# A change to a kernel

A Trainium2 kernel in raw Bass. Each change is traced through the code before it is run; then its result is given, and at the end why.

## The inputs

From the reference program:

~~~python
kernel_name = 'mk_decoder_preln_d1_seqx_r4_457c2c'
~~~

The reference program's inputs, by name, type and shape:

~~~text
x: float32 [4, 512, 512]
itok_BxS_13_99985: int32 [4, 512]
ctx_2048: float32 [4, 512, 512]
L0_attn_w_qkv: float32 [512, 6144]
L0_attn_w_gates: float32 [512, 16]
L0_attn_w_out: float32 [2048, 512]
L0_ffn_gate_w: float32 [8, 512]
L0_ffn_expert_gate: float32 [8, 352, 512]
L0_ffn_expert_up: float32 [8, 352, 512]
L0_ffn_expert_down: float32 [8, 512, 352]
L0_ffn_shared_gate: float32 [704, 512]
L0_ffn_shared_up: float32 [704, 512]
L0_ffn_shared_down: float32 [512, 704]
~~~

## The kernel

This version passes the check below. Parts that the changes do not touch are left out, as marked.

~~~python
from contextlib import ExitStack
import concourse.bass as bass
from concourse import mybir
F32 = mybir.dt.float32
F32R = mybir.dt.float32r
ALU = mybir.AluOpType
ACT = mybir.ActivationFunctionType
P = 128
BATCH, SEQ, D = 4, 512, 512
T = BATCH * SEQ
KC = D // P
TILES = T // P
TB = SEQ // P
HEADS, DH = 16, 128
SOFTCAP = 50.0
SCALE = DH ** -0.5
EPS = 1e-5
PCOLS = sum(SEQ - P * j for j in range(TB))
# ... lines 19 to 28 stand in the diff
IC = -(-INNER // P)
SC = -(-SHARED // P)
GROUPS = HEADS // TB
U = HEADS * BATCH
CT_COLS = TOKEN_EXPERTS * KC * D
SH_UP_COLS, SH_DOWN_COLS = KC * 2 * SHARED, SC * D
UP, DOWN = KC * 2 * INNER, IC * D
EXP_AT = CT_COLS + SH_UP_COLS + SH_DOWN_COLS
# ... lines 37 to 39 left out
def build(nc, x, token_ids, wqk_in, wv_in, wgates, wo_in, pre, router, out):
    with ExitStack() as ctx:
        I32, U32 = mybir.dt.int32, mybir.dt.uint32
# ... lines 43 to 55 left out
        bank = [ctx.enter_context(nc.psum_tensor(f"bank{i}", [P, 512], F32)) for i in range(8)]
        sb = Region(SBUF0)
# ... lines 58 to 60 left out
        ones = sb("ones", [P, P])
        neghalf = sb("neghalf", [P, TB])
        iota = sb("iota", [P, ETILES])
        stats = sb("stats", [P, TB, 6])
        meanvar = sb("meanvar", [P, TB, 2])
        vareps = sb("vareps", [P, TB])
# ... lines 67 to 73 stand in the diff
        ids_e = sb("ids_e", [P, ETILES], U32)
        expert_x = sb("expert_x", [P, XTILES], I32)
# ... lines 76 to 78 left out
        expert_end = sb("expert_end", [P, EXPERTS], I32)
        router_w = sb("router_w", [P, KC, EXPERTS])
        rows = sb("rows", [P, TB, D])
# ... lines 82 to 87 left out
        sb = Region(first_region)
# ... lines 89 to 91 left out
        sb = Region(weights_at)
        expert_w = sb("expert_w", [P, 2, 2 * (UP + DOWN)], F32R)
        second_region = weights_at + 4 * 2 * (UP + DOWN)
        sb = Region(second_region)
# ... lines 96 to 107 left out
        NE = EXPERTS * TILES
# ... lines 109 to 112 left out
                    sb(f"{name}_{n}", [P, NE]) for n in ("chosen", "running", "ahead", "places", "above", "restart"))
# ... lines 114 to 116 left out
                self.full, self.upto, self.base = (sb(f"{name}_{n}", [P, EXPERTS]) for n in ("full", "upto", "base"))
        by_router = Routing("by_router", routing_at)
        sb = by_router.region
        x3T = sb("x3T", [P, 2, D])
        logits = sb("logits", [P, NE])
# ... lines 122 to 132 left out
        def x3(t):
            return x3_early[:, t, :] if t < PT else x3_late[:, t - PT, :]
        sb = Region(second_region)
# ... lines 136 to 143 left out
        wo = sb("wo", [P, 2, 2, D], F32R)
        wo_hi, wo_lo = wo[:, :, 0], wo[:, :, 1]
        o_hi = sb("o_hi", [P, 2, SEQ], F32R)
        o_lo = sb("o_lo", [P, 2, SEQ], F32R)
# ... lines 148 to 153 stand in the diff
        p_hi = sb("p_hi", [P, PCOLS], F32R)
        p_lo = sb("p_lo", [P, PCOLS], F32R)
        assert sb.at <= raw_at
        v_odd = sb("v_odd", [P, 2, TB, D], F32R)
# ... lines 158 to 169 left out
        assert sb_pre.at <= sb.at
        meta_fill = Region(first_region + 4 * 2 * CT_COLS)("meta_fill", [P, P, 2])
        zeros = sb("zeros", [P, D])
        assert sb.at <= nc.sbuf_usable_end
        wqk_parts = nc.dram_tensor("wqk_parts", (HEADS, 2, P, 2 * KC * DH), F32, kind="Internal").ap()
# ... lines 175 to 181 stand in the diff
        names = """x_tile0 x_tile1 x_tile2 x_tile3 x_loaded const_ready ln_eps ln_rstd xn_ready xr_ready x3_ready xnT_ready xnT_hi_done xnT_lo_done
        wg_loaded wg_hi_done wg_split gateT_ready gateT_copied gate_ready gate_exp
# ... lines 184 to 196 left out
        S = {n: sem(n) for n in names.split()}
        scat = [S[f"scat{i}"] for i in range(TB)]
        gath = [S[f"gath{i}"] for i in range(PT)]
        XT, AT, YB = 4, 5, 7
        LOGITS_STEP, ROUTE_STEP, META_STEP = 4, 6, 12
        ZTILES = 4
# ... lines 203 to 210 left out
        def by_twos(engine, step, start, stop):
            if start % 2:
                step(start // 2, 1)
                start += 1
            with engine.Fori(start // 2, stop // 2) as i:
                step(i, 0)
                step(i, 1)
            if stop % 2:
                step(stop // 2, 0)
# ... lines 220 to 251 left out
        def _(sp):
# ... lines 253 to 258 left out
            def load_half(c, h, done):
                sp.dma_start(plain(wqk[:, c, :, :, :].rearrange("p l k n -> p (l k n)")), wqk_parts[h, c]).then_inc(S[done], 16)
# ... lines 261 to 265 left out
            def load_ct(e):
                sp.dma_start(plain(store[:, e, :, :, :].rearrange("p l k n -> p l (k n)")), pre_parts[:, :, e * KC * D:(e + 1) * KC * D]).then_inc(S["ct_loaded"], 16)
# ... lines 268 to 280 left out
            for b in range(1, BATCH):
                sp.dma_start(resid[:, TB * b:TB * b + TB, :], xv[:, TB * b:TB * b + TB, :]).then_inc(S["x_loaded"], 16)
            sp.dma_start(router_w[:, :, :], router).then_inc(S["router_loaded"], 16)
# ... lines 284 to 290 stand in the diff
                    if u - 1 == HEADS:
                        sp.wait_ge(S["wo_stored"], 16 * HEADS)
# ... lines 293 to 330 left out
                if 2 <= u < 2 + len(fills):
                    rows_of, done, at = fills[u - 2]
# ... lines 333 to 337 left out
                if u == U - 2 * TB:
                    sp.wait_ge(S["pre_stored"], 16 * CT_JOBS)
                    sp.wait_ge(S["k_ready"], HEADS * (BATCH - 1))
                    load_ct(0)
                if u == U - TB:
                    sp.wait_ge(S["vt_ready"], U)
                    load_ct(3)
# ... lines 345 to 361 stand in the diff
                n = NSTEPS[ph]
                for g in (n - 2, n - 1):
# ... lines 364 to 381 stand in the diff
            def load_expert(e):
                at = EXP_AT + e * (UP + DOWN)
# ... lines 384 to 387 left out
                for part, used, lo, n in (("up", "e_xT_ready", 0, UP), ("down", "e_aT_ready", UP, DOWN)):
                    if e:
                        sp.wait_ge(S[f"{part}_loaded"], 16 * e)
                    if e >= 2:
                        sp.wait_ge(S[used], tiles_before + 1)
                    sp.dma_start(plain(expert_w[:, e % 2, 2 * lo:2 * lo + 2 * n].rearrange("p (l n) -> p l n", l=2)),
                                 pre_parts[:, :, at + lo:at + lo + n]).then_inc(S[f"{part}_loaded"], 16)
# ... lines 395 to 414 left out
        def _(pool):
# ... lines 416 to 420 left out
            def rsqrt(n):
                pool.wait_ge(S["ln_eps"], n + 1)
                nc.gpsimd.tensor_tensor(rstd[:, :], vareps[:, :], neghalf[:, :], ALU.pow).then_inc(S["ln_rstd"], 1)
            def low(raw, hi, lo, hi_done, n, done):
                pool.wait_ge(S[hi_done], n)
                nc.gpsimd.tensor_tensor(lo, raw, hi.bitcast(F32), ALU.subtract).then_inc(S[done], 1)
# ... lines 427 to 442 left out
            nc.gpsimd.memset(ones[:, :], 1.0).then_inc(S["const_ready"], 1)
            nc.gpsimd.iota(iota[:, :], [[1, ETILES]], base=0, channel_multiplier=0, allow_small_or_imprecise_dtypes=True).then_inc(S["const_ready"], 1)
            nc.gpsimd.memset(zeros[:, :], 0.0).then_inc(S["zeros_ready"], 1)
            nc.gpsimd.memset(meta_fill[:, :, 1], 0.0).then_inc(S["zeros_ready"], 1)
            nc.gpsimd.iota(meta_fill[:, :, 0], [[1, P]], base=T, channel_multiplier=0, allow_small_or_imprecise_dtypes=True).then_inc(S["zeros_ready"], 1)
            for c in range(TOPK):
                nc.gpsimd.iota(meta_src[:, :, c, 0], [[P, TILES]], base=0, channel_multiplier=1, allow_small_or_imprecise_dtypes=True).then_inc(S["zeros_ready"], 1)
# ... lines 450 to 455 left out
            def mask(u):
                pool.wait_ge(S["exp_done"], u + 1)
                for diagonal in (probs[:, 0:2 * SEQ].rearrange("p (a c) -> p a c", a=2)[:, :, 0:P],
                                 probs[:, POFF[3]:POFF[3] + 2 * P].rearrange("p (a c) -> p a c", a=2)):
                    nc.gpsimd.tensor_tensor(diagonal, diagonal, causal[:, :, :], ALU.mult).then_inc(S["masked"], 1)
            def sum_keys(u, masked=None):
# ... lines 462 to 464 left out
                nc.gpsimd.tensor_tensor(key_sums[:, P:], probs[:, P:SEQ], probs[:, POFF[1]:POFF[1] + SEQ - P], ALU.add).then_inc(S["sums_step"], 1)
                pool.wait_ge(S["sums_step"], 2 * u + 1)
                nc.gpsimd.tensor_tensor(key_sums[:, 2 * P:], key_sums[:, 2 * P:], probs[:, POFF[2]:POFF[2] + 2 * P], ALU.add).then_inc(S["sums_step"], 1)
                pool.wait_ge(S["sums_step"], 2 * u + 2)
# ... lines 469 to 475 stand in the diff
                if u:
                    mask(u - 1)
# ... lines 478 to 487 left out
                    low_v(u // TB + 1, 1)
                if 0 <= u - PRE_SLOT < PRE_JOBS:
# ... lines 490 to 496 stand in the diff
                if b and h == LN_X + 1 or b + 1 < BATCH and h == LN_IN + 1:
                    rsqrt(ln)
                    ln += 1
            last = U - 1
            for i, (at, n) in enumerate(((0, P), (POFF[1], P), (POFF[3], P), (POFF[2], P))):
                pool.wait_ge(S["exp_done"], last + 1 + (0, 1, 1, 2)[i])
                nc.gpsimd.tensor_tensor(probs[:, at:at + n], probs[:, at:at + n], causal[:, 0, :], ALU.mult).then_inc(S["masked"], 1)
# ... lines 504 to 508 left out
            for i in range(TB):
                pool.wait_ge(scat[i], 16 * BATCH)
            pieces = [(to[:, k:k + n, :], part, first + k * to.shape[2]) for to, part, first, n in (
                (sh_up_hi, 0, CT_COLS, 1), (sh_up_lo, 1, CT_COLS, 1),
                (sh_down_hi, 0, CT_COLS + SH_UP_COLS, SC // 2), (sh_down_lo, 1, CT_COLS + SH_UP_COLS, SC // 2)) for k in range(0, to.shape[1], n)]
            pool.wait_ge(S["pre_stored"], 16 * PRE_JOBS)
            for n, (to, part, first) in enumerate(pieces):
# ... lines 516 to 532 stand in the diff
            for t in range(TILES):
                for c in range(TOPK):
                    if t:
                        pool.wait_ge(S[f"meta_sent{c}"], 16 * t)
                    nc.gpsimd.indirect_dma_start(meta, bass.IndirectOffsetOnAxis(slot_e[c][:, t:t + 1], 0), meta_src[:, t, c, :], None).then_inc(S[f"meta_sent{c}"], 16)
            def gather(g):
# ... lines 539 to 542 left out
                nc.gpsimd.indirect_dma_start(rows[:, g % 2, :], None, x3_rows, bass.IndirectOffsetOnAxis(ids_e[:, g:g + 1], 0)).then_inc(S[f"e_row{g % 2}"], 16)
            def add_rows(g):
# ... lines 545 to 547 left out
                nc.gpsimd.indirect_dma_start(out, bass.IndirectOffsetOnAxis(ids_e[:, g:g + 1], 0), rows[:, 2 + g % 2, :], None, compute_op=ALU.add).then_inc(S["e_added"], 16)
# ... lines 549 to 560 left out
        def _(act):
# ... lines 562 to 584 left out
            def xnT_high(t, of):
# ... lines 586 to 589 left out
                nc.scalar.activation(xnT[b % 2][0][:, :, i * P:i * P + P], bank[of][:, :].rearrange("p (k n) -> p k n", k=KC), ACT.Copy).then_inc(S["xnT_hi_done"], 1)
            def v_high(n, of):
# ... lines 592 to 595 left out
                nc.scalar.activation(v_of[g % 2][0][:, t, :], bank[of][:, :], ACT.Copy).then_inc(S["v_hi_done"], 1)
# ... lines 597 to 691 left out
            def step(ph, i, j, first=False, last=False, wait=True, following=None):
                g = 2 * i + j
                W, H = WIDTH[ph], HALVES[ph]
                act.wait_ge(S[f"{ph}_up"], g + 1)
                if not first:
                    act.wait_ge(S[f"{ph}_aT_ready"], g)
                for half in range(H):
                    nc.scalar.activation(act_sb[:, half * W:half * W + W], bank[2 * half][:, 0:W], ACT.Silu).then_inc(S[f"{ph}_silu"], 1)
                if following:
                    xT_high(following, 0)
                elif not last:
                    xT_high(ph, g + 1)
                if not first and ph != "s":
                    y_copy(ph, i - 1 + j, 1 - j, wait)
                if ph == "s" and not first:
                    act.wait_ge(S["s_y"], g)
                if ph == "e" and first:
                    act.wait_ge(S["s_y"], TILES)
                aT_high(ph, g)
            def feed_forward(ph, begun=False):
# ... lines 712 to 714 left out
                step(ph, 0, 0, first=True)
                step(ph, 0, 1, wait=False)
                step(ph, 1, 0, wait=False)
                by_twos(act, lambda i, j: step(ph, i, j), 3, n - 1)
                step(ph, (n - 1) // 2, (n - 1) % 2, last=True)
                y_copy(ph, (n - 1) // 2, (n - 1) % 2)
# ... lines 721 to 737 stand in the diff
            by_twos(act, lambda i, j: step("s", i, j), LOGITS_STEP + 1, TILES - 1)
            step("s", TILES // 2 - 1, 1, last=True, following="e")
            feed_forward("e", begun=True)
        @block.vector
        def _(dve):
            steps = [0]
            def link(instruction):
                steps[0] += 1
                instruction.then_inc(S["step"], 1)
                dve.wait_ge(S["step"], steps[0])
            def ln_stats(n, t):
                link(nc.vector.bn_stats(stats[:, t % TB, :], resid[:, t, :]))
            def ln_eps(n):
# ... lines 751 to 753 left out
                nc.vector.tensor_scalar(vareps[:, :], meanvar[:, :, 1], EPS, None, ALU.add).then_inc(S["ln_eps"], 1)
            def ln_apply(n, t, target, done):
                dve.wait_ge(S["ln_rstd"], n + 1)
                i = t % TB
                nc.vector.tensor_scalar(target, resid[:, t, :], meanvar[:, i, 0:1], rstd[:, i:i + 1],
                                        ALU.subtract, ALU.mult).then_inc(S[done], 1)
            def count(w, prefix, prefix_done):
                n = NE
                running, ahead, restart = w.running, w.ahead, w.restart
                by = lambda a: a[:, 0:n].rearrange("p (e t) -> p e t", e=EXPERTS)
                link(nc.vector.memset(restart[:, 0:n], 1.0))
                link(nc.vector.memset(by(restart)[:, :, 0], 0.0))
# ... lines 766 to 772 stand in the diff
                link(nc.vector.tensor_scalar(places[:, 0:TILES], iota[:, 0:TILES], float(P), None, ALU.mult))
# ... lines 774 to 787 stand in the diff
                experts, n = EXPERTS, NE
                by = lambda a: a[:, 0:n].rearrange("p (e t) -> p e t", e=experts)
                dve.wait_ge(prefix_done, 1)
                link(nc.vector.tensor_tensor(by(w.places), by(w.ahead), w.base[:, 0:experts].unsqueeze(2).to_broadcast([P, experts, TILES]), ALU.add))
                for one, slot in choices:
                    link(nc.vector.tensor_tensor(w.above[:, 0:n], w.places[:, 0:n], one[:, 0:n], ALU.mult))
                    link(nc.vector.tensor_reduce(w.slot_f[:, :], w.above[:, 0:n].rearrange("p (e t) -> p t e", e=experts), mybir.AxisListType.X, ALU.add))
                    link(nc.vector.tensor_copy(slot[:, :], w.slot_f[:, :]))
            def route_tiles(w, tiles, tile_expert):
                experts = EXPERTS
                owners = w.tile_of[:, 0:tiles, 0:experts - 1]
                link(nc.vector.tensor_tensor(owners, iota[:, 0:tiles].unsqueeze(2).to_broadcast([P, tiles, experts - 1]),
                                             w.upto[:, 0:experts - 1].unsqueeze(1).to_broadcast([P, tiles, experts - 1]), ALU.is_ge))
                link(nc.vector.tensor_reduce(w.tile_f[:, 0:tiles], owners, mybir.AxisListType.X, ALU.add))
                link(nc.vector.tensor_copy(tile_expert[:, :], w.tile_f[:, 0:tiles]))
            def by_ids():
                dve.wait_ge(S["ids_loaded"], 16)
                dve.wait_ge(S["const_ready"], 9)
                link(nc.vector.memset(ids_ge[:, 0, :], 1.0))
                link(nc.vector.memset(ids_ge[:, TOKEN_EXPERTS, :], 0.0))
# ... lines 808 to 831 stand in the diff
                hi, lo = (a[:, :, i * P:i * P + P] for a in xnT[b % 2])
                nc.vector.tensor_tensor(lo, bank[of][:, :].rearrange("p (k n) -> p k n", k=KC), hi.bitcast(F32), ALU.subtract).then_inc(S["xnT_lo_done"], 1)
            def v_low(n, of):
                g, t = divmod(n, TB)
                dve.wait_ge(S["v_hi_done"], n + 1)
                hi, lo = (a[:, t, :] for a in v_of[g % 2])
                nc.vector.tensor_tensor(lo, bank[of][:, :], hi.bitcast(F32), ALU.subtract).then_inc(S["v_lo_done"], 1)
            def lo_part(lo, ps, hi, hi_done, done, n):
                dve.wait_ge(S[hi_done], n)
                nc.vector.tensor_tensor(lo, ps, hi.bitcast(F32), ALU.subtract).then_inc(S[done], 1)
            def y_add(u, i, of=7):
# ... lines 843 to 845 left out
                nc.vector.scalar_tensor_tensor(out=row, in0=bank[of][:, :], scalar=factor[:, u % 2, i:i + 1], in1=row,
                                               op0=ALU.mult, op1=ALU.add).then_inc(S["y_added"], 1)
            def p_part(u):
# ... lines 849 to 852 left out
                nc.vector.tensor_tensor(p_lo[:, :], probs[:, :], p_hi[:, :].bitcast(F32), ALU.subtract).then_inc(S["p_lo_done"], 1)
            def p_last():
                u = U - 1
                dve.wait_ge(S["pv_ready"], u)
                for i, (lo, n) in enumerate(LAST_PARTS):
                    dve.wait_ge(S["masked"], 2 * u + (1, 3, 4)[i])
                    link(nc.vector.tensor_copy(p_hi[:, lo:lo + n], probs[:, lo:lo + n]))
                    nc.vector.tensor_tensor(p_lo[:, lo:lo + n], probs[:, lo:lo + n], p_hi[:, lo:lo + n].bitcast(F32), ALU.subtract).then_inc(S["p_lo_done"], 1)
            def o_low(u):
                lo_part(o_lo[:, u % 2, :], bank[5][:, :], o_hi[:, u % 2, :], "o_hi_done", "o_lo_done", u + 1)
            def y_factors(u):
                b, h = divmod(u, HEADS)
                dve.wait_ge(S["sum_ready"], u + 1)
                nc.vector.tensor_reduce(denom[:, 0, :], bank[6][:, :].rearrange("p (t k) -> p t k", t=TB), mybir.AxisListType.X, ALU.add).then_inc(S["den_summed"], 1)
# ... lines 867 to 869 left out
            def gate_plus(b):
                dve.wait_ge(S["gate_exp"], b + 1)
                of = gate_den[:, TB * b:TB * b + TB, :]
# ... lines 873 to 884 left out
            for u in range(U):
# ... lines 886 to 911 left out
                if b + 1 < BATCH and LN_IN <= h < LN_IN + 2:
                    if h == LN_IN:
                        dve.wait_ge(S["x_loaded"], 16 * (BATCH - 1))
# ... lines 915 to 923 left out
                if b and LN_X + 2 <= h < LN_X + 4:
                    for i in range(2 * (h - LN_X - 2), 2 * (h - LN_X - 2) + 2):
                        if b > 1:
                            dve.wait_ge(scat[i], 16 * (b - 1))
# ... lines 928 to 935 left out
                if u % TB == 0 and g < GROUPS:
                    for k in range(KC // 2, KC):
                        dve.wait_ge(S["wv_hi_done"], KC * g + k + 1)
                        nc.vector.tensor_tensor(wv_lo[:, k, :], wv_raw[:, k, :], wv_hi[:, k, :].bitcast(F32), ALU.subtract).then_inc(S["wv_split_dve"], 1)
# ... lines 940 to 947 left out
            def ln_apply_x():
                for i in range(TB):
                    dve.wait_ge(scat[i], 16 * (BATCH - 1))
                    ln_apply(ln, TB * (BATCH - 1) + i, xrows[:, i, :], "xr_ready")
            def weights_ready(part, g):
                loads = dve.value_load(loads_e[0:1, g:g + 1], min_val=16, max_val=16 * EXPERTS)
                dve.wait_ge(S[part], loads)
            def xT_low(ph, g):
                if ph == "e":
                    weights_ready("up_loaded", g)
                dve.wait_ge(S[f"{ph}_xT_hi"], g + 1)
                nc.vector.tensor_tensor(xT_lo[:, :, :], bank[XT][:, :].rearrange("p (k n) -> p k n", k=KC), xT_hi[:, :, :].bitcast(F32), ALU.subtract).then_inc(S[f"{ph}_xT_lo"], 1)
            def copy_row(t, j):
                source = x3(t) if isinstance(t, int) else x3_late[:, bass.ds(t - PT, 1), :].rearrange("p a d -> p (a d)")
                nc.vector.tensor_copy(rows[:, j, :], source).then_inc(S["s_row"], 1)
            def shared_add(t):
                dve.wait_ge(S["s_y"], t + 1)
                row = resid[:, bass.ds(t, 1), :].rearrange("p a d -> p (a d)")
                nc.vector.tensor_tensor(row, bank[YB][:, :], row, ALU.add).then_inc(S["s_y_out"], 1)
            def step(ph, g, j=0, first=False, last=False, rows_left=True, following=None):
                W, H = WIDTH[ph], HALVES[ph]
                for i in range(H):
                    dve.wait_ge(S[f"{ph}_silu"], H * g + i + 1)
                    part = act_sb[:, i * W:i * W + W]
                    if ph == "e":
                        nc.vector.scalar_tensor_tensor(out=part, in0=bank[1][:, 0:W], scalar=meta_all[:, g, 1:2], in1=part, op0=ALU.mult, op1=ALU.mult).then_inc(S["e_act"], 1)
                    else:
                        nc.vector.tensor_tensor(part, part, bank[2 * i + (ph != "x")][:, 0:W], ALU.mult).then_inc(S[f"{ph}_act"], 1)
                if ph == "e" and first:
                    shared_add(TILES - 1)
                if following:
                    xT_low(following, 0)
                elif not last:
                    xT_low(ph, g + 1)
                    if ph == "s" and rows_left:
                        copy_row(g + 2, j)
                if ph == "s" and not first:
                    shared_add(g - 1)
                if ph == "e":
                    weights_ready("down_loaded", g)
                parts = aT_parts(ph)
                for c0, c1 in parts:
                    w = chunk(ph, c0)[1]
                    read = sum(p[0] // KC <= c0 // KC for p in parts)
                    dve.wait_ge(S[f"{ph}_aT_hi"], len(parts) * g + read)
                    nc.vector.tensor_tensor(aT_lo[0:w, c0:c1, :], aT_bank(ph, c0, c1, w), aT_hi[0:w, c0:c1, :].bitcast(F32), ALU.subtract).then_inc(S[f"{ph}_aT_lo"], 1)
            def add_x(t):
                dve.wait_ge(gath[t % PT], 16 * (t // PT) + 16)
                row = resid[:, t, :]
                nc.vector.tensor_tensor(row, row, x3(t), ALU.add).then_inc(S["x_added"], 1)
            def stats_3(t):
                dve.wait_ge(S["x_added"], t + 1)
                ln_stats(2 * BATCH + t // TB, t)
                if t % TB == TB - 1:
                    ln_eps(2 * BATCH + t // TB)
            def apply_3(b):
                for i in range(TB):
                    ln_apply(2 * BATCH + b, TB * b + i, x3(TB * b + i), "x3_ready")
# ... lines 1006 to 1010 left out
            step("x", 0, first=True)
            ln_stats_x()
            step("x", 1)
# ... lines 1014 to 1051 stand in the diff
            nc.vector.tensor_tensor(by_expert, by_expert, over(row_max[:, :]), ALU.subtract).then_inc(S["minus_max"], 1)
            step("s", LOGITS_STEP, LOGITS_STEP % 2)
            dve.wait_ge(S["exp_router"], 1)
            link(nc.vector.tensor_reduce(row_sum[:, :], by_expert, mybir.AxisListType.X, ALU.add))
            link(nc.vector.reciprocal(row_sum[:, :], row_sum[:, :]))
            link(nc.vector.tensor_tensor(by_expert, by_expert, over(row_sum[:, :]), ALU.mult))
# ... lines 1058 to 1079 left out
            nc.vector.tensor_tensor(by_router.chosen[:, :], choice[0][:, :], choice[1][:, :], ALU.add).then_inc(S["chosen_ready"], 1)
# ... lines 1081 to 1083 left out
            dve.wait_ge(S["prefix_read"], 1)
# ... lines 1085 to 1090 left out
            owners, tile_f = by_router.tile_of[:, :, :], by_router.tile_f
            link(nc.vector.tensor_reduce(tile_f[:, :], owners[:, :, 0::2], mybir.AxisListType.X, ALU.add))
            link(nc.vector.tensor_reduce(odd_f[:, :], owners[:, :, 1::2], mybir.AxisListType.X, ALU.add))
            nc.vector.tensor_tensor(place_e[:, :], tile_f[:, :], odd_f[:, :], ALU.subtract).then_inc(S["route_e_done"], 1)
# ... lines 1095 to 1104 left out
        def _(pe):
            def count_ahead(chosen, to, n):
                pe.wait_ge(S["chosen_ready"], n)
                nc.tensor.matmul(to[:, 0:NE], earlier[:, :], chosen[:, :], start=True, stop=True)
                nc.tensor.matmul(to[:, NE:2 * NE], ones[:, :], chosen[:, :], start=True, stop=True).then_inc(S["prefix_ready"], 1)
# ... lines 1110 to 1176 left out
            def sum_probs(u):
# ... lines 1178 to 1180 left out
                for i in range(TB):
                    of = key_sums if i else probs
# ... lines 1183 to 1188 left out
            def output_in_turn(u, i):
                if u == 0 and i == 0:
                    pe.wait_ge(S["prefix_read"], 1)
# ... lines 1192 to 1319 left out
            pe.wait_ge(S["ct_loaded"], 16 * TOKEN_EXPERTS)
# ... lines 1321 to 1328 left out
            by_twos(pe, x_step, 2, XTILES - 1)
            x_step((XTILES - 1) // 2, (XTILES - 1) % 2, last=True)
            down("x", XTILES - 1, *matrix(XTILES - 1), True)
            def transpose_x3(t):
                pe.wait_ge(S["x3_ready"], t + 1)
                if t >= 2:
                    pe.wait_ge(S["x3_copied"], t - 1)
# ... lines 1336 to 1354 stand in the diff
            def s_step(i, j, first=False, last=False, second=True):
                g = 2 * i + j
                up("s", g, shared, first)
                if not last:
                    transpose_rows("s", i + j, 1 - j)
                if not first:
# ... lines 1361 to 1372 stand in the diff
            count_ahead(by_router.chosen, bank[YB], 2)
            pe.wait_ge(S["prefix_e_read"], 1)
            by_twos(pe, s_step, ROUTE_STEP, TILES - 1)
            def place(g):
                return pe.value_load(place_e[0:1, bass.ds(g, 1)], min_val=0, max_val=1)
            def e_up(g, p, first=False):
                products = [[lambda k, at=part + c * INNER: expert_w[:, bass.ds(p, 1), at + 2 * INNER * k:at + 2 * INNER * k + INNER].rearrange("p a n -> p (a n)")
                             for part in (0, UP)] for c in range(2)]
# ... lines 1381 to 1444 left out
~~~

## The check

Each version is built for the chip and then run in the instruction-level simulator with its race detector on. The run must end, and the outputs must be finite and agree with the reference within bounds. A version can fail by a data race, a semaphore race, a deadlock, NaN or inf, wrong values, a read of memory that it has not written, or a refusal by the build. The simulator fills memory that was never written with NaN and refuses most reads of bytes that still belong to an earlier tile.

## Change 1, to the kernel above

~~~diff
--- before.py
+++ after.py
@@ -19,10 +19,11 @@
 POFF = {0: 0, 1: SEQ, 3: 2 * SEQ - P, 2: 2 * SEQ}
 VOCAB, TOKEN_EXPERTS = 25000, 4
 IDS_PER_EXPERT = VOCAB // TOKEN_EXPERTS
-PARTS = 2
-PT = TILES // PARTS
-XPART = PT + TOKEN_EXPERTS - 1
-XTILES = PARTS * XPART
+PT = TILES // 2
+XTILES = TILES + TOKEN_EXPERTS - 1
+XBEFORE = (TILES - TB) - (TOKEN_EXPERTS - 1)
+XEARLY = TILES - TB + TOKEN_EXPERTS
+CLASSES = 3 * TOKEN_EXPERTS
 EXPERTS, TOPK, INNER = 8, 2, 352
 SHARED = 2 * INNER
 ETILES = TOPK * T // P + EXPERTS - 1
@@ -67,7 +68,6 @@
         rstd = sb("rstd", [P, TB])
         ids = sb("ids", [P, TILES], I32)
         slot_x = sb("slot_x", [P, TILES], U32)
-        slot_part = sb("slot_part", [P, TILES], U32)
         slot_e = [sb(f"slot_e{c}", [P, TILES], U32) for c in range(TOPK)]
         meta_src = sb("meta_src", [P, TILES, TOPK, 2])
         meta_all = sb("meta_all", [P, ETILES, 2])
@@ -148,6 +148,10 @@
         q_hi, q_lo, k_hi, k_lo = (sb(n, [P, SEQ], F32R) for n in ("q_hi", "q_lo", "k_hi", "k_lo"))
         by_id = Routing("by_id", sb.at)
         ids_ge = by_id.region("ids_ge", [P, TOKEN_EXPERTS + 1, TILES])
+        class_len, class_end, class_base = (by_id.region(f"class_{n}", [P, CLASSES]) for n in ("len", "end", "base"))
+        whole, past_first, past_second, step_first, step_second = (
+            by_id.region(n, [P, TOKEN_EXPERTS]) for n in ("whole", "past_first", "past_second", "step_first", "step_second"))
+        class_of = by_id.region("class_of", [P, XTILES, CLASSES - 1])
         xrows = sb("xrows", [P, TB, D])
         assert by_id.region.at <= sb.at
         probs = sb("probs", [P, PCOLS])
@@ -175,7 +179,7 @@
         wo_parts = nc.dram_tensor("wo_parts", (HEADS, P, 2 * D), F32, kind="Internal").ap()
         wv_parts = nc.dram_tensor("wv_parts", (GROUPS, P, 2 * KC * D), F32, kind="Internal").ap()
         pre_parts = nc.dram_tensor("pre_parts", (P, 2, PRE_COLS), F32, kind="Internal").ap()
-        xs = [nc.dram_tensor(f"xs{part}", (XPART * P, D), F32, kind="Internal").ap() for part in range(PARTS)]
+        xs = nc.dram_tensor("xs", (XTILES * P, D), F32, kind="Internal").ap()
         xs_out = nc.dram_tensor("xs_out", (XTILES * P, D), F32, kind="Internal").ap()
         x3_rows = nc.dram_tensor("x3_rows", (T + P, D), F32, kind="Internal").ap()
         meta = nc.dram_tensor("meta", (ETILES * P, 2), F32, kind="Internal").ap()
@@ -284,7 +288,7 @@
             def fill(rows_of, done, at, tiles):
                 sp.dma_start(rows_of.rearrange("(t p) d -> p t d", p=P)[:, at:at + tiles, :],
                              zeros[:, :].unsqueeze(1).to_broadcast([P, tiles, D])).then_inc(S[done], 16)
-            fills = [(xs[part], "zero_filled_x", at) for part in range(PARTS) for at in range(0, XPART, ZTILES)]
+            fills = [(xs, "zero_filled_x", at) for at in range(0, XTILES, ZTILES)]
             sp.wait_ge(S["zeros_ready"], 5)
             for u in range(U):
                 if u > HEADS:
@@ -345,17 +349,17 @@
                 if u == U - TB + 1:
                     sp.wait_ge(S["pv_ready"], U - TB)
                     load_ct(1)
-            sp.wait_ge(S["zero_filled_x"], 16 * PARTS * -(-XPART // ZTILES))
+            sp.wait_ge(S["zero_filled_x"], 16 * len(fills))
             def load_row(ph, source, g, j):
                 sp.dma_start(rows[:, j, :], source[bass.ds(g * P, P)]).then_inc(S[f"{ph}_row{j}"], 16)
             def store_y(ph, target, g, j):
                 sp.wait_ge(S[f"{ph}_y_out"], g + 1)
                 sp.dma_start(target[bass.ds(g * P, P)], rows[:, 2 + j, :]).then_inc(S[f"{ph}_y_stored{j}"], 16)
-            def step(ph, source, target, i, j, first=False, load=True, source_at=0):
+            def step(ph, source, target, i, j, first=False, load=True):
                 g = 2 * i + j
                 if load:
                     sp.wait_ge(S[f"{ph}_xT_ready"], g + 1)
-                    load_row(ph, source, g + 2 - source_at, j)
+                    load_row(ph, source, g + 2, j)
                 if not first:
                     store_y(ph, target, g - 1, 1 - j)
             def last_steps(ph, source, target):
@@ -364,18 +368,18 @@
                     step(ph, source, target, g // 2, g % 2, load=False)
                 store_y(ph, target, n - 1, (n - 1) % 2)
             for i in range(TB):
-                sp.wait_ge(scat[i], 16 * BATCH // PARTS)
-            load_row("x", xs[0], 0, 0)
-            load_row("x", xs[0], 1, 1)
+                sp.wait_ge(scat[i], 16 * (BATCH - 1))
+            load_row("x", xs, 0, 0)
+            load_row("x", xs, 1, 1)
             sp.wait_ge(S["k_ready"], U)
             load_ct(2)
             load_wo(U - 1)
-            step("x", xs[0], xs_out, 0, 0, True)
-            by_twos(sp, lambda i, j: step("x", xs[0], xs_out, i, j), 1, XPART - 2)
+            step("x", xs, xs_out, 0, 0, True)
+            by_twos(sp, lambda i, j: step("x", xs, xs_out, i, j), 1, XBEFORE - 2)
             for i in range(TB):
                 sp.wait_ge(scat[i], 16 * BATCH)
-            by_twos(sp, lambda i, j: step("x", xs[1], xs_out, i, j, source_at=XPART), XPART - 2, XTILES - 2)
-            last_steps("x", xs[1], xs_out)
+            by_twos(sp, lambda i, j: step("x", xs, xs_out, i, j), XBEFORE - 2, XTILES - 2)
+            last_steps("x", xs, xs_out)
             def store_x3(t):
                 sp.wait_ge(S["x3_ready"], t + 1)
                 sp.dma_start(x3_rows[t * P:(t + 1) * P], x3(t)).then_inc(S["x3_stored"], 16)
@@ -469,7 +473,7 @@
                 nc.gpsimd.tensor_tensor(key_sums[:, 3 * P:], key_sums[:, 3 * P:], probs[:, POFF[3]:POFF[3] + P], ALU.add).then_inc(S["sums_done"], 1)
             def scatter_x(b, i):
                 pool.wait_ge(S["xr_ready"], TB * b + i + 1)
-                nc.gpsimd.indirect_dma_start(xs[b * PARTS // BATCH], bass.IndirectOffsetOnAxis(slot_part[:, TB * b + i:TB * b + i + 1], 0), xrows[:, i, :], None).then_inc(scat[i], 16)
+                nc.gpsimd.indirect_dma_start(xs, bass.IndirectOffsetOnAxis(slot_x[:, TB * b + i:TB * b + i + 1], 0), xrows[:, i, :], None).then_inc(scat[i], 16)
             ln = 1
             for u in range(U):
                 b, h = divmod(u, HEADS)
@@ -490,7 +494,7 @@
                     low_pre(u - PRE_SLOT)
                 if b and LN_X + 3 <= h < LN_X + 5:
                     if b == 1 and h == LN_X + 3:
-                        pool.wait_ge(S["zero_filled_x"], 16 * PARTS * -(-XPART // ZTILES))
+                        pool.wait_ge(S["zero_filled_x"], 16 * -(-XTILES // ZTILES))
                         pool.wait_ge(S["route_x_done"], 1)
                     for i in range(2 * (h - LN_X - 3), 2 * (h - LN_X - 3) + 2):
                         scatter_x(b - 1, i)
@@ -516,17 +520,26 @@
                 pool.wait_ge(S["x_xT_ready"], n + 2)
                 flat = plain(to.rearrange("p k n -> p (k n)"))
                 nc.gpsimd.dma_start(flat, pre_parts[:, part, first:first + flat.shape[1]]).then_inc(S["sh_loaded"], 16)
-            for part in range(PARTS):
-                tiles = XPART * (part + 1)
-                for j in range(2):
-                    pool.wait_ge(S[f"x_y_stored{j}"], 16 * ((tiles + 1 - j) // 2))
-                for i in range(PT):
-                    t = PT * part + i
-                    if i >= 2:
-                        pool.wait_ge(gath[i - 2], 16 * (part + 1))
-                    nc.gpsimd.indirect_dma_start(x3(t), None, xs_out[0:tiles * P, :], bass.IndirectOffsetOnAxis(slot_x[:, t:t + 1], 0)).then_inc(gath[i], 16)
-                for b in range(BATCH // PARTS):
-                    rsqrt(2 * BATCH + BATCH // PARTS * part + b)
+            def gather_x(t):
+                if t >= 2:
+                    pool.wait_ge(gath[(t - 2) % PT], 16 * ((t - 2) // PT) + 16)
+                tiles = XEARLY if t < PT else XTILES
+                nc.gpsimd.indirect_dma_start(x3(t), None, xs_out[0:tiles * P, :], bass.IndirectOffsetOnAxis(slot_x[:, t:t + 1], 0)).then_inc(gath[t % PT], 16)
+            for j in range(2):
+                pool.wait_ge(S[f"x_y_stored{j}"], 16 * len(range(j, XEARLY, 2)))
+            for t in range(TB + 1):
+                gather_x(t)
+            rsqrt(2 * BATCH)
+            for t in range(TB + 1, PT):
+                gather_x(t)
+            for j in range(2):
+                pool.wait_ge(S[f"x_y_stored{j}"], 16 * len(range(j, XTILES, 2)))
+            gather_x(PT)
+            rsqrt(2 * BATCH + 1)
+            for t in range(PT + 1, TILES):
+                gather_x(t)
+            for b in range(2, BATCH):
+                rsqrt(2 * BATCH + b)
             pool.wait_ge(S["zeros_ready"], 5)
             pool.wait_ge(S["meta_filled"], 16)
             pool.wait_ge(S["route_e_done"], 1)
@@ -721,17 +734,16 @@
             xT_high("x", 0)
             o_part(U - 1)
             feed_forward("x", begun=True)
-            def copy_x3T(part):
-                for t in range(PT * part, PT * part + PT):
+            def copy_x3T():
+                for t in range(TILES):
                     act.wait_ge(S["x3_T"], t + 1)
                     if t >= 2:
                         act.wait_ge(S["logits_ready"], t - 1)
                     nc.scalar.activation(x3T[:, t % 2, :], bank[t % 2][:, :], ACT.Copy).then_inc(S["x3_copied"], 1)
-            copy_x3T(0)
             xT_high("s", 0)
             step("s", 0, 0, first=True)
             by_twos(act, lambda i, j: step("s", i, j), 1, LOGITS_STEP)
-            copy_x3T(1)
+            copy_x3T()
             step("s", LOGITS_STEP // 2, 0)
             act.wait_ge(S["minus_max"], 1)
             nc.scalar.activation(logits[:, :], logits[:, :], ACT.Exp).then_inc(S["exp_router"], 1)
@@ -766,7 +778,7 @@
                 link(nc.vector.tensor_tensor_scan(running[:, 0:n], restart[:, 0:n], prefix[:, n:2 * n], 0.0, ALU.mult, ALU.add))
                 link(nc.vector.tensor_tensor(ahead[:, 0:n], running[:, 0:n], prefix[:, n:2 * n], ALU.subtract))
                 nc.vector.tensor_tensor(ahead[:, 0:n], ahead[:, 0:n], prefix[:, 0:n], ALU.add).then_inc(prefix_done, 1)
-            def route_ends(w, part_end=None):
+            def route_ends(w):
                 experts, n = EXPERTS, NE
                 running, places, above, full, upto, base = w.running, w.places, w.above, w.full, w.upto, w.base
                 by = lambda a: a[:, 0:n].rearrange("p (e t) -> p e t", e=experts)
@@ -774,14 +786,8 @@
                 link(nc.vector.tensor_tensor(by(above), by(running)[:, :, TILES - 1].unsqueeze(2).to_broadcast([P, experts, TILES]),
                                              places[:, 0:TILES].unsqueeze(1).to_broadcast([P, experts, TILES]), ALU.is_gt))
                 link(nc.vector.tensor_reduce(full[:, 0:experts], by(above), mybir.AxisListType.X, ALU.add))
-                if not part_end:
-                    link(nc.vector.tensor_scalar(full[:, :], full[:, :], 1.0, None, ALU.max))
+                link(nc.vector.tensor_scalar(full[:, :], full[:, :], 1.0, None, ALU.max))
                 link(nc.vector.tensor_tensor_scan(upto[:, 0:experts], ones[:, 0:experts], full[:, 0:experts], 0.0, ALU.mult, ALU.add))
-                if part_end:
-                    last = slice(experts // 2 - 1, experts // 2)
-                    link(nc.vector.tensor_scalar(base[:, last], upto[:, last], -1.0, float(part_end), ALU.mult, ALU.add))
-                    link(nc.vector.tensor_tensor(full[:, last], full[:, last], base[:, last], ALU.add))
-                    link(nc.vector.tensor_tensor_scan(upto[:, 0:experts], ones[:, 0:experts], full[:, 0:experts], 0.0, ALU.mult, ALU.add))
                 link(nc.vector.tensor_tensor(base[:, 0:experts], upto[:, 0:experts], full[:, 0:experts], ALU.subtract))
                 link(nc.vector.tensor_scalar(base[:, 0:experts], base[:, 0:experts], float(P), None, ALU.mult))
             def route_slots(w, choices, prefix_done):
@@ -808,24 +814,70 @@
                 for e in range(1, TOKEN_EXPERTS):
                     link(nc.vector.tensor_scalar(ids_ge[:, e, :], ids[:, :], float(e * IDS_PER_EXPERT), None, ALU.is_ge))
                 link(nc.vector.memset(by_id.chosen[:, :], 0.0))
-                for part in range(PARTS):
-                    of = slice(PT * part, PT * part + PT)
-                    chosen = by_id.chosen[:, :].rearrange("p (e t) -> p e t", t=TILES)[:, TOKEN_EXPERTS * part:TOKEN_EXPERTS * (part + 1), of]
-                    done = nc.vector.tensor_tensor(chosen, ids_ge[:, 0:TOKEN_EXPERTS, of], ids_ge[:, 1:, of], ALU.subtract)
-                done.then_inc(S["chosen_ready"], 1)
+                chosen = by_id.chosen[:, :].rearrange("p (e t) -> p e t", t=TILES)[:, 0:TOKEN_EXPERTS, :]
+                nc.vector.tensor_tensor(chosen, ids_ge[:, 0:TOKEN_EXPERTS, :], ids_ge[:, 1:, :], ALU.subtract).then_inc(S["chosen_ready"], 1)
+            def per_expert(a):
+                return a.unsqueeze(2).to_broadcast([P, TOKEN_EXPERTS, TILES])
+            def classes_x():
+                E4 = TOKEN_EXPERTS
+                by = lambda a: a[:, 0:E4 * TILES].rearrange("p (e t) -> p e t", e=E4)
+                w, places = by_id, by_id.places[:, 0:TILES]
+                each = lambda a: a.unsqueeze(1).to_broadcast([P, E4, TILES])
+                link(nc.vector.tensor_scalar(places, iota[:, 0:TILES], float(P), None, ALU.mult))
+                link(nc.vector.tensor_tensor(by(w.above), per_expert(by(w.running)[:, :, TILES - 1]), each(places), ALU.is_gt))
+                link(nc.vector.tensor_reduce(w.full[:, 0:E4], by(w.above), mybir.AxisListType.X, ALU.add))
+                link(nc.vector.tensor_scalar(places, places, float(P - 1), None, ALU.add))
+                link(nc.vector.tensor_tensor(by(w.above), per_expert(by(w.running)[:, :, TILES - TB - 1]), each(places), ALU.is_gt))
+                link(nc.vector.tensor_reduce(class_len[:, 0:E4], by(w.above), mybir.AxisListType.X, ALU.add))
+                link(nc.vector.tensor_tensor(class_len[:, E4:2 * E4], w.full[:, 0:E4], class_len[:, 0:E4], ALU.is_gt))
+                link(nc.vector.tensor_tensor(class_len[:, 2 * E4:], w.full[:, 0:E4], class_len[:, 0:E4], ALU.subtract))
+                link(nc.vector.tensor_tensor(class_len[:, 2 * E4:], class_len[:, 2 * E4:], class_len[:, E4:2 * E4], ALU.subtract))
+            def class_places():
+                E4 = TOKEN_EXPERTS
+                link(nc.vector.tensor_tensor_scan(class_end[:, :], ones[:, 0:CLASSES], class_len[:, :], 0.0, ALU.mult, ALU.add))
+                link(nc.vector.tensor_tensor(class_base[:, :], class_end[:, :], class_len[:, :], ALU.subtract))
+                link(nc.vector.tensor_scalar(class_base[:, :], class_base[:, :], float(P), None, ALU.mult))
+                link(nc.vector.tensor_scalar(past_first[:, :], class_len[:, 0:E4], float(P), None, ALU.mult))
+                link(nc.vector.tensor_scalar(past_second[:, :], past_first[:, :], float(P), None, ALU.add))
+                link(nc.vector.tensor_tensor(step_first[:, :], class_base[:, E4:2 * E4], past_first[:, :], ALU.subtract))
+                link(nc.vector.tensor_tensor(step_second[:, :], class_base[:, 2 * E4:], past_second[:, :], ALU.subtract))
+                link(nc.vector.tensor_tensor(step_second[:, :], step_second[:, :], step_first[:, :], ALU.subtract))
+                link(nc.vector.tensor_tensor(step_first[:, :], step_first[:, :], class_base[:, 0:E4], ALU.subtract))
+            def slots_x():
+                E4 = TOKEN_EXPERTS
+                n = E4 * TILES
+                by = lambda a: a[:, 0:n].rearrange("p (e t) -> p e t", e=E4)
+                w = by_id
+                link(nc.vector.tensor_tensor(by(w.places), by(w.ahead), per_expert(class_base[:, 0:E4]), ALU.add))
+                for past, more in ((past_first, step_first), (past_second, step_second)):
+                    link(nc.vector.tensor_tensor(by(w.above), by(w.ahead), per_expert(past[:, :]), ALU.is_ge))
+                    link(nc.vector.tensor_tensor(by(w.above), by(w.above), per_expert(more[:, :]), ALU.mult))
+                    link(nc.vector.tensor_tensor(w.places[:, 0:n], w.places[:, 0:n], w.above[:, 0:n], ALU.add))
+                link(nc.vector.tensor_tensor(w.above[:, 0:n], w.places[:, 0:n], w.chosen[:, 0:n], ALU.mult))
+                link(nc.vector.tensor_reduce(w.slot_f[:, :], w.above[:, 0:n].rearrange("p (e t) -> p t e", e=E4), mybir.AxisListType.X, ALU.add))
+                link(nc.vector.tensor_copy(slot_x[:, :], w.slot_f[:, :]))
+            def tiles_x():
+                tile_f = by_id.tile_f[:, 0:XTILES]
+                link(nc.vector.tensor_tensor(class_of[:, :, :], iota[:, 0:XTILES].unsqueeze(2).to_broadcast([P, XTILES, CLASSES - 1]),
+                                             class_end[:, 0:CLASSES - 1].unsqueeze(1).to_broadcast([P, XTILES, CLASSES - 1]), ALU.is_ge))
+                link(nc.vector.tensor_reduce(tile_f, class_of[:, :, :], mybir.AxisListType.X, ALU.add))
+                for k in (1, 2):
+                    link(nc.vector.tensor_scalar(class_of[:, :, 0], class_of[:, :, k * TOKEN_EXPERTS - 1], float(-TOKEN_EXPERTS), None, ALU.mult))
+                    link(nc.vector.tensor_tensor(tile_f, tile_f, class_of[:, :, 0], ALU.add))
+                nc.vector.tensor_copy(expert_x[:, :], tile_f).then_inc(S["route_x_done"], 1)
             def route_x(u):
                 if u == 1:
                     dve.wait_ge(S["prefix_ready"], 1)
                     count(by_id, bank[7], S["prefix_read"])
                 elif u == 2:
-                    route_ends(by_id, XPART)
+                    dve.wait_ge(S["prefix_read"], 1)
+                    classes_x()
                 elif u == 3:
-                    route_slots(by_id, [(by_id.chosen, slot_x)], S["prefix_read"])
+                    class_places()
                 elif u == 4:
-                    route_tiles(by_id, XTILES, expert_x)
-                    link(nc.vector.tensor_copy(slot_part[:, 0:PT], by_id.slot_f[:, 0:PT]))
-                    link(nc.vector.tensor_scalar(slot_part[:, PT:], by_id.slot_f[:, PT:], float(-XPART * P), None, ALU.add))
-                    nc.vector.tensor_scalar(expert_x[:, XPART:], by_id.tile_f[:, XPART:XTILES], float(-TOKEN_EXPERTS), None, ALU.add).then_inc(S["route_x_done"], 1)
+                    slots_x()
+                elif u == 5:
+                    tiles_x()
             def xnT_low(t, of):
                 b, i = divmod(t, TB)
                 dve.wait_ge(S["xnT_hi_done"], t + 1)
@@ -1014,38 +1066,35 @@
             ln_apply_x()
             step("x", 2)
             step("x", 3)
-            with dve.Fori(4, XPART + 3) as g:
+            with dve.Fori(4, XEARLY + 1) as g:
                 step("x", g)
-            for g in range(XPART + 3, XTILES):
-                step("x", g, last=g == XTILES - 1)
-                k, part = divmod(g - XPART - 3, 3)
-                if k < BATCH // PARTS:
-                    if part < 2:
-                        for t in (TB * k + 2 * part, TB * k + 2 * part + 1):
-                            add_x(t)
-                            stats_3(t)
-                    else:
-                        apply_3(k)
-            def copy_logits(part):
-                n = PT * EXPERTS
-                dve.wait_ge(S["logits_ready"], PT * (part + 1))
-                nc.vector.tensor_copy(logits[:, n * part:n * part + n], bank[2][:, 0:n]).then_inc(S["logits_read"], 1)
+            def take_x(*tiles):
+                for t in tiles:
+                    add_x(t)
+                    stats_3(t)
+            step("x", XTILES - 2)
+            take_x(0, 1)
+            step("x", XTILES - 1, last=True)
+            take_x(2, 3)
+            apply_3(0)
             copy_row(0, 0)
             copy_row(1, 1)
-            copy_logits(0)
             xT_low("s", 0)
             step("s", 0, first=True)
-            for b in range(BATCH // PARTS, BATCH):
-                for t in range(TB * b, TB * b + TB):
-                    add_x(t)
-                    stats_3(t)
-                g = b - BATCH // PARTS + 1
-                step("s", g, g % 2)
-                apply_3(b)
-            for g in range(BATCH // PARTS + 1, LOGITS_STEP):
-                step("s", g, g % 2)
-            copy_logits(1)
-            dve.wait_ge(S["logits_read"], PARTS)
+            take_x(4, 5, 6)
+            step("s", 1, 1)
+            take_x(7)
+            apply_3(1)
+            take_x(8)
+            step("s", 2, 0)
+            take_x(9, 10, 11)
+            step("s", 3, 1)
+            apply_3(2)
+            take_x(12, 13, 14, 15)
+            apply_3(3)
+            dve.wait_ge(S["logits_ready"], TILES)
+            nc.vector.tensor_copy(logits[:, :], bank[2][:, 0:NE]).then_inc(S["logits_read"], 1)
+            dve.wait_ge(S["logits_read"], 1)
             by_expert = logits[:, :].rearrange("p (t e) -> p t e", e=EXPERTS)
             over = lambda a: a.unsqueeze(2).to_broadcast([P, TILES, EXPERTS])
             link(nc.vector.tensor_reduce(row_max[:, :], by_expert, mybir.AxisListType.X, ALU.max))
@@ -1336,19 +1385,17 @@
                 for k in range(KC):
                     last = nc.tensor.transpose(bank[t % 2][:, k * P:k * P + P], x3(t)[:, k * P:k * P + P], ident[:, :])
                 last.then_inc(S["x3_T"], 1)
-            def route_logits(part):
-                start, stop = PT * part, PT * part + PT
-                transpose_x3(start)
-                for t in range(start, stop):
-                    if t + 1 < stop:
+            def route_logits():
+                transpose_x3(0)
+                for t in range(TILES):
+                    if t + 1 < TILES:
                         transpose_x3(t + 1)
                     pe.wait_ge(S["x3_copied"], t + 1)
                     for k in range(KC):
-                        last = nc.tensor.matmul(bank[2][:, (t - start) * EXPERTS:(t - start + 1) * EXPERTS], x3T[:, t % 2, k * P:k * P + P], router_w[:, k, :],
+                        last = nc.tensor.matmul(bank[2][:, t * EXPERTS:(t + 1) * EXPERTS], x3T[:, t % 2, k * P:k * P + P], router_w[:, k, :],
                                                 start=(k == 0), stop=(k == KC - 1))
                     last.then_inc(S["logits_ready"], 1)
             pe.wait_ge(S["router_loaded"], 16)
-            route_logits(0)
             pe.wait_ge(S["sh_loaded"], 16 * SH_PIECES)
             shared = [[lambda k, m=m, j=j: m[:, k, j * INNER:(j + 1) * INNER] for m in (sh_up_hi, sh_up_lo)] for j in range(4)]
             shared_down = [lambda c, w, m=m: m[0:w, c, :] for m in (sh_down_hi, sh_down_lo)]
@@ -1361,12 +1408,11 @@
                     down("s", g - 1, *shared_down, second)
                 transpose_act("s", g)
             transpose_rows("s", 0, 0)
-            pe.wait_ge(S["logits_read"], 1)
             s_step(0, 0, first=True)
             for g in range(1, LOGITS_STEP):
                 s_step(g // 2, g % 2, second=g > 1)
-            route_logits(1)
-            pe.wait_ge(S["logits_read"], PARTS)
+            route_logits()
+            pe.wait_ge(S["logits_read"], 1)
             for g in range(LOGITS_STEP, ROUTE_STEP):
                 s_step(g // 2, g % 2)
             pe.wait_ge(S["s_y_out"], ROUTE_STEP - 1)
~~~

### Trace

1. The hunks in order.
- Constants: `PT`=8, `XTILES`=19 (was 22), `XBEFORE`=9, `XEARLY`=16, `CLASSES`=12.
- `slot_part` is dropped.
- Class buffers are added to the `by_id` region, under `xrows`.
- One `xs` of 19 tiles replaces two of 11.
- SP: fills, the `zero_filled_x` wait, `scat` waits of 48 then 64, and loop bounds.
- Pool: scatter through `slot_x`, fill wait, and new gather order with `x_y_stored`, `gath` and `rsqrt`.
- ACT: `copy_x3T` runs once.
- DVE: `route_ends` is trimmed, `by_ids` has 4 rows, and `classes_x`, `class_places`, `slots_x`, `tiles_x` and `route_x` u=5 are new.
- DVE tail: new order of x steps, `take_x`, `apply_3`, `copy_row` and s steps, with one logits copy.
- PE: `route_logits` runs once, into `bank[2]`.

2. Class arithmetic. `running` at tile index 11 is c12. The test `> 128t+127` counts floor(c12/128), and `full` is ceil(n/128). The four floors sum to at least ceil((1536-4*127)/128)=9, which matches `XBEFORE`. Class 0 holds at most 12 tiles and class 1 at most 4, so tokens of tiles 0..11 lie below tile 16 = `XEARLY`. The four ceilings sum to at most 19. The bounds hold.

3. Slots. `step_second` is computed while `step_first` is still base1-past1, and only afterwards does `step_first` lose base0. A token with ahead past `past_first` lands at base1+ahead-past1, and one past `past_second` at base2+ahead-past2. In `tiles_x`, column 0 is overwritten but only columns 3 and 7 are read later; a surplus tile gives 11-8=3. Values stay in 0..3. Every op in these routines is linked, and the unlinked `ahead` op is covered by `dve.wait_ge(S["prefix_read"], 1)`.

4. Space under `xrows` (8192 B per partition). Six 128-column arrays take 3072. If `tile_of` has 39*7 elements it takes 1092, and the small arrays take about 320. `ids_ge` takes 320, the class arrays 144+80, and `class_of` 836. The total is near 5.9 KB, over 2 KB below the assert. The call of `route_x(u)` is left out; u=0 already falls through it.

5. Fills. `range(0,19,4)` gives 5 DMAs, and both waits ask for 80. The tail count sits in left-out lines; the old `xs` of 11 tiles also needed a short tail, and that line does not name the removed `XPART`.

6. SP loop. Step 0 loads row tile 2. `by_twos` 1..7 runs g=1..6 and loads 3..8, so nothing past tile 8 is read before `scat` reaches 64. Then g=7..16 loads 9..18, g=17 and 18 store 16 and 17, and the last store is 18. That makes 19 stores, 10 even and 9 odd, as Pool waits.

7. Does a batch-3 scatter into `xs` race with loads of tiles 0..8? Those tiles are class 0 and are filled by tiles below 12, so the real rows are disjoint. The detector's footprint for an indirect write is not shown. If it were all of `xs`, the loads after `scat` 48 would overlap it. This remains a possible second fault. Counts on `scat[i]` are ordered, because `ln_apply_x` waits for 48 before batch 3 is produced.

8. Pool gathers. Tiles 0..4 are issued once 16 tiles of `xs_out` are stored. `rsqrt(8)` needs `ln_eps` 9, from `take_x(2, 3)`, which needs only gathers 2 and 3. Gathers 5..7 follow, then all 19 stores, then gather 8 and `rsqrt(9)`. DVE's `take_x(7)` precedes `apply_3(1)`, so `ln_eps` 10 arrives. Before gather t, `gath[(t-2)%8]` is waited: t=10 asks `gath[0]` for 32, and t=9 asks `gath[7]` for 16. No cycle appears.

9. DVE x steps: 0..3, Fori 4..16, 17, 18, so 19. `take_x(0, 1)` needs tile 15 stored, which SP does at g=16, and that needs nothing later from DVE. `rows[0]` holds tile 18; DVE's earlier `xT_low` of 18 waited `x_xT_hi` 19, after PE's transpose, so its overwrite is ordered.

10. Logits. One bank takes 16*8=128 fp32 columns, and PE's groups run in sequence. PE finishes s steps 0..3 before transposing into banks 0 and 1. DVE copies after `logits_ready` 16 and waits `logits_read` 1 before reducing. This place is sound.

11. Newly adjacent DVE instructions: `take_x(2, 3)`, `apply_3(0)`, `copy_row(0, 0)`, `copy_row(1, 1)`. `apply_3(0)` writes `x3(0)`..`x3(3)` through `ln_apply(... x3(...), "x3_ready")`, an increment with no wait behind it. `copy_row` issues `nc.vector.tensor_copy(rows[:, j, :], source)` at once, reading `x3(0)` then `x3(1)`. Is the write's completion waited on? Inside `apply_3` the printed waits are `ln_rstd` >= 9, met before the first of these writes. `copy_row` has no wait, and nothing stands between the calls.

12. Did the removed order have a cover? `apply_3(0)` ran at g=16. Linked `stats_3(4)` and later DVE instructions, with x steps up to 21, followed before `copy_row(0, 0)`; a `link` wait on a later instruction of the in-order queue covers the earlier writes. Those instructions no longer stand between. Elsewhere this kernel guards such reads: `stats_3` waits on `x_added`, and dependent DVE ops go through `link`. The Trainium skill's VectorE page says the DRAIN does not make a same-engine read-after-write safe without a semaphore. It also says one intervening op removed the staleness on silicon, so the bytes may come out right, but no semaphore orders the accesses.

13. Other copies. `copy_row(2, 0)` in s step 0 comes after `xT_low("s", 0)`, whose `s_xT_hi` wait depends on row 0's copy, itself later than `apply_3(0)`. `copy_row(4)` in s step 2 follows linked `take_x(8)`. Only rows 0 and 1 are bare. Lines 1006-1010, after the printed body of `apply_3`, are left out; the printed text has no wait on `x3_ready` in DVE.

14. Weighing. Routing, counts, space and progress close. The unordered read of `x3(0)` and `x3(1)` is in program text on every schedule, and the `xs` footprint adds a weaker doubt of the same kind. The forecast is a data race reported on the DVE read of `x3(0)`.

Verdict before the run: it fails with a data race (chance of passing: 27 in 100).

### Result

The version failed with a data race.

~~~text
RaceCondition: Single-core race (core 0)
READ(x3_early_80) without proper synchronization with prior op WRITE(x3_early_80) which is DVE instruction #1084, but this READ is only synchronized with DVE instructions through #1083.
Prior Instruction I-7122 : DVE TensorScalarPtr wait:S[ln_rstd]>=9 out=[dt.float32@x3_early_80_set:[[4096, 128], [1, 512]]] in=[dt.float32@resid_49_set:[[8192, 128], [1, 512]], dt.float32@meanvar_56_set:[[8, 128], [1, 1]], dt.float32@rstd_58_set:[[4, 128], [1, 1]]] op0=AluOpType.subtract reverse0=False op1=AluOpType.mult reverse1=False apply_transpose=False is_tensor_scalar_addr=False is_scalar_tensor_tensor=False is_tensor_tensor_scan=False negate_second_output=False  update:S[x3_ready]++1
Current Instruction I-7129 : DVE TensorCopy out=[dt.float32@rows_72_set:[[2048, 128], [1, 512]]] in=[dt.float32@x3_early_80_set:[[4096, 128], [1, 512]]]  update:S[s_row]++1
~~~

## Trying a fix

Step 11 found it: I-7122, DVE instruction #1084, is a write by `apply_3(0)` that only increments `x3_ready`, and I-7129 is the bare `copy_row(0, 0)`, synchronized through #1083. The repair must supply a wait for those writes; one at `TB` covers both bare copies.

~~~diff
--- before.py
+++ after.py
@@ -1078,4 +1078,5 @@
             take_x(2, 3)
             apply_3(0)
+            dve.wait_ge(S["x3_ready"], TB)
             copy_row(0, 0)
             copy_row(1, 1)
~~~

Four increments of `x3_ready` come from `apply_3(0)`, all issued before the wait, so it neither deadlocks nor counts a later batch; rows 0 to 3 are then ordered before their copies. Rows 4 and up already follow linked `take_x` statistics. No space changes. The remaining risk is a later fault that this one hid, in left-out lines or in the routed values; the reordered tail otherwise closes, which makes a pass likely. Chance of passing: 85 in 100.

The patched version passed the check.

The run confirms the cause; the patched version was not run on a chip. The wait is a real completion wait and cures the fault with the new order kept. At `TB` it also holds the two copies for `x3(2)` and `x3(3)`, which they do not read; waits at 1 and 2 before the two copies would be enough for rows 0 and 1. The sentence of the try on rows 4 and up does not hold for rows 12 to 15: `apply_3(3)` writes them after the last `take_x`. Their copies are covered by the wait on `logits_ready` at `TILES`, since PE's transposes wait on `x3_ready`, and by the linked row-maximum reduction after it.

## Why change 1 failed

The rule that decides the case is on the Trainium skill's VectorE page: neither program order nor DRAIN makes a same-engine read-after-write safe. In the order before the change, waits of linked work in between covered the writes. In that page's measured cases one intervening DVE op removed the stale reads; here three stand between write and read for both rows, so on silicon the copies may read the right bytes. That is an observation about other cases and not an ordering: no semaphore wait covers these writes.

The trace in hindsight. The forecast was right. Step 11 decided it, and step 12 named the linked work that used to cover the pair; its g=16 and 21 recount correctly (11+3+2, and 22 tiles). A sentence of step 3 is false, without effect on the forecast: it says that every op in these routines is linked, but the last op of `tiles_x`, the copy into `expert_x`, only increments `route_x_done`. Step 13's claim that `copy_row(2, 0)` is covered rests on PE's wait on the row copy, which is in left-out lines; in the patched version the wait at `TB` covers that row as well. Step 5 leaves the tail fill to left-out lines, and step 4 assumes the shape of `tile_of`. The doubt of step 7, the footprint of the `xs` scatter against early loads, is also in the patched version, where the checker reported nothing; that settles it for the simulator only.

To carry over. When a reorder changes what stands between VectorE writes and the VectorE reader that consumes them, check that a semaphore wait that covers those writes still comes before the reader, and list the linked instructions whose waits covered the pair in the old order.
